# A change to a kernel

A Trainium2 kernel in raw Bass. Each change is traced through the code before it is run; then its result is given, and at the end why.

## The inputs

From the reference program:

~~~python
kernel_name = 'mk_prb_d1_jaxref_r8_4a0a99'
_drawn_inputs = setup_inputs
def setup_inputs(seed: int=0):
    np.random.seed(seed)
    _w = jnp.asarray
    def _L0_attn_setup():
        import jax, jax.numpy as jnp
        import numpy as np
        import math
        B, T, D = (4, 512, 128)
        H, DK, DV, C = (8, 128, 128, 64)
        def _rms_norm(x, eps=1e-06):
            return x * jax.lax.rsqrt(jnp.mean(x * x, axis=-1, keepdims=True) + eps)
        key = jax.random.key(seed)
        ks = jax.random.split(key, 7)
        s = 0.02
        return {'x': jax.random.normal(ks[0], (B, T, D), jnp.float32), 'Wq': jax.random.normal(ks[1], (H * DK, D), jnp.float32) * s, 'Wk': jax.random.normal(ks[2], (H * DK, D), jnp.float32) * s, 'Wv': jax.random.normal(ks[3], (H * DV, D), jnp.float32) * s, 'Wg': jax.random.normal(ks[4], (H, D), jnp.float32) * s, 'bg': jnp.full((H,), 3.0, jnp.float32), 'Wo': jax.random.normal(ks[5], (D, H * DV), jnp.float32) * s, 'qk_gain': jnp.asarray(4.0, jnp.float32)}
    _L0_attn_in = _L0_attn_setup()
    def _L0_ffn_setup():
        import jax, jax.numpy as jnp
        import numpy as np
        N, T, D = (4, 512, 128)
        NUM_EXPERTS = 8
        EXPERT_CAP = 2.0
        MLP_RATIO = 4
        HIDDEN = MLP_RATIO * D
        key = jax.random.key(seed)
        k1, k2, k3, k4 = jax.random.split(key, 4)
        x = jax.random.normal(k1, (N, T, D), dtype=jnp.float32)
        gate_w = jax.random.truncated_normal(k2, -2.0, 2.0, (D, NUM_EXPERTS), dtype=jnp.float32) * 0.02
        w1 = jax.random.normal(k3, (NUM_EXPERTS, D, HIDDEN), dtype=jnp.float32) * 0.02
        w2 = jax.random.normal(k4, (NUM_EXPERTS, HIDDEN, D), dtype=jnp.float32) * 0.02
        return {'x': x, 'gate_w': gate_w, 'w1': w1, 'w2': w2}
    _L0_ffn_in = _L0_ffn_setup()
    _d = {'L0_attn_x': _L0_attn_in['x'], 'L0_attn_Wq': _L0_attn_in['Wq'], 'L0_attn_Wk': _L0_attn_in['Wk'], 'L0_attn_Wv': _L0_attn_in['Wv'], 'L0_attn_Wg': _L0_attn_in['Wg'], 'L0_attn_bg': _L0_attn_in['bg'], 'L0_attn_Wo': _L0_attn_in['Wo'], 'L0_attn_qk_gain': _L0_attn_in['qk_gain'], 'L0_ffn_gate_w': _L0_ffn_in['gate_w'], 'L0_ffn_w1': _L0_ffn_in['w1'], 'L0_ffn_w2': _L0_ffn_in['w2']}
    _x0 = _d['L0_attn_x']
    _d['L0_attn_x'] = jax.random.normal(jax.random.fold_in(jax.random.key(seed), 1), (8, 256, 128), dtype=_x0.dtype)
    del _x0
    return _d
def setup_inputs(seed=0):
    import zlib
    import numpy as np
    out = dict(_drawn_inputs(seed))
    spreads = {'L0_attn_bg': (3.0, 0.6)}
    factors = {'L0_attn_Wg': 35.011, 'L0_ffn_gate_w': 8.0, 'L0_ffn_w1': 8.0, 'L0_ffn_w2': 8.0}
    for name, (base, spread) in spreads.items():
        noise = np.random.default_rng([zlib.crc32(name.encode()), seed]).standard_normal(out[name].shape)
        drawn = base * np.exp(spread * noise) if base else spread * noise
        out[name] = jnp.asarray(drawn.astype(out[name].dtype))
    for name, factor in factors.items():
        out[name] = (out[name] * factor).astype(out[name].dtype)
    return out
~~~

## The kernel

This version passes the check below. Parts that the changes do not touch are left out, as marked.

~~~python
import math
import concourse.bass as bass
from concourse import mybir
from contextlib import ExitStack
def norm_attention_and_expert_choice_ffn_kernel(
    nc: bass.Bass,
    x: bass.AP,
    Wq: bass.AP,
    Wk: bass.AP,
    Wv: bass.AP,
    Wg: bass.AP,
    bg: bass.AP,
    Wo: bass.AP,
    qk_gain: bass.AP,
    gate_w: bass.AP,
    w1: bass.AP,
    w2: bass.AP,
    out: bass.AP,
):
    fp32 = mybir.dt.float32
    fp32r = mybir.dt.float32r
    fp16 = mybir.dt.float16
# ... lines 23 to 25 left out
    ALU = mybir.AluOpType
    ACT = mybir.ActivationFunctionType
    AX = mybir.AxisListType
    ds = bass.ds
    P = 128
    B, T, D = x.shape
    HT = T // P
    NT = B * HT
    H = Wg.shape[0]
    C = 64
    G = 4
    GW = G * P
    E = gate_w.shape[1]
    F = w1.shape[2]
    FT = F // P
    K = 2 * T // E
    BP = B * K // P
    TOPS = 8
    LN_EPS, RMS_EPS = 1e-5, 1e-6
    NEG = -1.0e30
    TINY = 1.0e-15
    UNIT = 2.0 * P
    assert D == P and HT == 2 and T == 4 * C and H == 2 * G and 2 * K == P and B * E == 64 and E == H
    def bc(ap, *shape):
        return ap.broadcast_to(list(shape))
    ctx = ExitStack()
    with ctx:
        def sb(name, shape, dt=fp32):
            return ctx.enter_context(nc.sbuf_tensor(name, shape, dt))
        def sem(name):
            return ctx.enter_context(nc.semaphore(name))
        def sems(name, n):
            return [sem(f"{name}{i}") for i in range(n)]
        bank = [ctx.enter_context(nc.psum_tensor(f"bank{i}", [P, 512], fp32)) for i in range(8)]
# ... lines 60 to 83 left out
        later = sb("later", [P, P])
        whole = sb("whole", [P, P])
# ... lines 86 to 90 left out
        left = sb("left", [B * E, T])
        emask = sb("emask", [B * E, E])
        NSLOT = B * K
# ... lines 94 to 96 left out
        with ExitStack() as c1:
            def sb1(name, shape, dt=fp32):
                return c1.enter_context(nc.sbuf_tensor(name, shape, dt))
            def sem1(name):
                return c1.enter_context(nc.semaphore(name))
# ... lines 102 to 128 left out
            DVE_TILES = 11
# ... lines 130 to 143 left out
            def _(sp):
                x_v = x.rearrange("b (h p) d -> p (b h) d", p=P)
                for m in range(4):
                    sp.dma_start(x_in[:, 4 * m:4 * m + 4, :], x_v[:, 4 * m:4 * m + 4, :]).then_inc(load_x[m], 16)
                sp.dma_start(wq_in[:, :, :], Wq.rearrange("(h p) d -> p h d", p=P)).then_inc(load_q, 16)
                sp.dma_start(wk_in[:, :, :], Wk.rearrange("(h p) d -> p h d", p=P)).then_inc(load_k, 16)
                sp.dma_start(wo_in[:, :], Wo).then_inc(load_o, 16)
                sp.dma_start(wv_in[:, :, :], Wv.rearrange("(h p) d -> p h d", p=P)).then_inc(load_v, 16)
                for loaded in (*load_x, load_q, load_k, load_o, load_v):
                    sp.wait_ge(loaded, 16)
                sp.wait_ge(load_g, 16)
                sp.wait_ge(load_s, 48)
# ... lines 156 to 158 left out
                def done(ins):
                    nonlocal n
                    n += 1
                    ins.then_inc(made, 1)
                    pool.wait_ge(made, n)
# ... lines 164 to 189 left out
                def done(name, ins):
                    nonlocal n
                    n += 1
                    assert act_at[name] == n, name
                    ins.then_inc(a, 1)
# ... lines 195 to 198 left out
                def weight_hi(w, j):
                    name = f"{'qk'[w]}{j}"
                    act.wait_ge(pe_s, pe_at[name])
                    dst = proj_w[:, w, 0, j * GW:(j + 1) * GW]
                    if w:
                        done(name, act.activation(dst, bank[2 + 2 * w + j][:, :], ACT.Copy))
                    else:
                        act.wait_ge(d, dve_at["sign"])
                        done(name, act.activation(dst, bank[2 + 2 * w + j][:, :], ACT.Copy, scale=sign[:, 0:1]))
# ... lines 208 to 228 left out
                def done(name, ins):
                    nonlocal n
                    n += 1
                    assert pe_at[name] == n, name
                    ins.then_inc(pe_s, 1)
# ... lines 234 to 256 left out
            def _(dve):
                n = 0
                def done(name, ins):
                    nonlocal n
                    n += 1
                    assert dve_at[name] == n, (name, n)
                    ins.then_inc(d, 1)
                def after(name):
                    dve.wait_ge(d, dve_at[name])
                done("zero", dve.memset(mv[:, :, :], 0.0))
                dve.wait_ge(load_g, 16)
                done("sign0", dve.tensor_scalar(sign[:, :], gain_in[:, :], 0.0, 2.0, ALU.is_ge, ALU.mult))
                after("sign0")
                done("sign", dve.tensor_scalar(sign[:, :], sign[:, :], -1.0, None, ALU.add))
                after("sign")
                done("gain_abs", dve.tensor_tensor(gain_abs[:, :], gain_in[:, :], sign[:, :], ALU.mult))
                after("gain_abs")
                done("cross_c", dve.tensor_scalar(cross_c[:, :], gain_abs[:, :], 1.0 / (UNIT * UNIT), None, ALU.mult))
                done("score_c0", dve.tensor_scalar(score_c[:, :], gain_abs[:, :], TINY, None, ALU.max))
                after("score_c0")
                done("score_c", dve.tensor_scalar(score_c[:, :], score_c[:, :], 1.0 / (math.sqrt(P) * UNIT * UNIT), None,
                                                  ALU.mult))
# ... lines 279 to 281 left out
                done("bmask", dve.reduce_sum(bmask[:, :], rows, AX.X))
                after("bmask")
                done("pick", dve.tensor_copy(pick_b[:, :, :], bc(bmask[:, :].unsqueeze(2), B * E, B, P)))
                dve.wait_ge(made, 4)
                done("tok_row", dve.tensor_copy(tok_row[:, :], row_i[:, :]))
                done("tok_col", dve.tensor_copy(tok_col[:, :], col_i[:, :]))
                for t in range(NT):
                    if t % 4 == 0:
                        dve.wait_ge(load_x[t // 4], 16)
                    done(f"st{t}", dve.bn_stats(stats[:, t, :], x_in[:, t, :]))
                after(f"st{NT - 1}")
                for t in range(NT):
                    done(f"mv{t}", dve.bn_aggr(mv[:, t, :], stats[:, t, :]))
                after(f"mv{NT - 1}")
                done("var", dve.tensor_scalar(var[:, :], mv[:, :, 1], LN_EPS, None, ALU.add))
                dve.wait_ge(a, act_at["rs"])
                done("nw1", dve.tensor_tensor(nw[:, :], rs[:, :], rs[:, :], ALU.mult))
                after("nw1")
                done("nw2", dve.tensor_tensor(nw[:, :], nw[:, :], var[:, :], ALU.mult))
                after("nw2")
                done("nw3", dve.tensor_scalar(nw[:, :], nw[:, :], -0.5, 1.5, ALU.mult, ALU.add))
                after("nw3")
                done("rstd", dve.tensor_tensor(rstd[:, :], rs[:, :], nw[:, :], ALU.mult))
                after("rstd")
                done("shift", dve.scalar_tensor_tensor(out=shift[:, :], in0=mv[:, :, 0], scalar=-1.0, in1=rstd[:, :],
                                                       op0=ALU.mult, op1=ALU.mult))
# ... lines 308 to 310 left out
                for w, name in enumerate("qk"):
                    for j in range(2):
# ... lines 313 to 315 left out
                        if w:
                            done(f"{name}{j}", dve.tensor_tensor(lo, src[:, :], hi, ALU.subtract))
                        else:
                            done(f"{name}{j}", dve.scalar_tensor_tensor(out=lo, in0=src[:, :], scalar=sign[:, 0:1],
                                                                        in1=hi, op0=ALU.mult, op1=ALU.subtract))
# ... lines 321 to 326 left out
        NB = 4
        FIND = 8
        with ExitStack() as c2:
            def sb2(name, shape, dt=fp32):
                return c2.enter_context(nc.sbuf_tensor(name, shape, dt))
            def sem2(name):
                return c2.enter_context(nc.semaphore(name))
            def sems2(name, n):
                return [sem2(f"{name}{i}") for i in range(n)]
# ... lines 336 to 353 left out
            top_t = sb2("top_t", [B * E, 2, K])
            qk = [sb2(f"qk{i}", [P, NB, GW]) for i in range(2)]
            junk = sb2("junk", [P, NB, G, P], bf16)
            ssq = [sb2(f"ssq{i}", [P, NB * G]) for i in range(2)]
            ms = sb2("ms", [P, NB * G])
            eps_c = sb2("eps_c", [P, NB * G])
            three_c = sb2("three_c", [P, NB * G])
            lms = sb2("lms", [P, NB * G])
            r0 = sb2("r0", [P, NB * G])
            nt = sb2("nt", [P, NB * G])
            vS = [sb2(f"vS{i}", [P, HT, GW]) for i in range(2)]
            qT = [sb2(f"qT{i}", [P, 2, G, T], fp16) for i in range(2)]
# ... lines 366 to 371 left out
            AT = sb2("AT", [P, G, 3, P])
# ... lines 373 to 375 left out
            pj = sems2("projected", 6)
            sq = sems2("squared", NB)
            raw = sems2("raw_copied", NB)
            vcp = sems2("v_copied", 2)
            mean = sems2("mean_sq", 2)
            lnm = sems2("ln_mean", 2)
            rsq = sems2("rsqrt", 2)
            newt = sem2("newton")
            nrm = sems2("normalised", 2)
            tr = sems2("transposed", NB)
            hi_s = sems2("hi_copied", NB)
            lo_s = sems2("lo_copied", NB)
            cross_s = sems2("cross_scores", 2)
            diag_s = sem2("chunk_scores")
# ... lines 390 to 402 left out
            early_pe = sem2("early_pe")
            early_act = sem2("early_act")
            early_dve = sem2("early_dve")
            pe_n = {name: n + 1 for n, name in enumerate(["logits", "n0", "n1", "decay", "probsT"])}
            act_n = {name: n + 1 for n, name in enumerate(["zexp", "zln", "gexp", "n0", "n1", "decay2", "decay3"])}
            dve_n = {name: n + 1 for n, name in enumerate(["z", "zn", "za", "gmax", "gsh", "logg", "gsum", "ginv",
                                                           "probs", "n0", "n1", "decay", "left"])}
            slots = sem2("slots_turned")
            asked = sem2("tokens_spread")
# ... lines 412 to 416 left out
            PJB = [bank[0], bank[1], bank[6]]
            TRB = [bank[2], bank[3]]
            DB, XB, OB = bank[4], bank[5], bank[7]
            block = c2.enter_context(nc.Block())
            @block.sync
            def _(sp):
                src = xT_all[:, :, :, :].bitcast(fp32).rearrange("p b c t -> p b (c t)")
                dst = xs[:, :, :].bitcast(fp32).rearrange("p c t -> p (c t)")
                sp.dma_start(dst, src[:, 2, :]).then_inc(xs_loaded, 16)
                sp.wait_ge(early_pe, pe_n["n1"])
                sp.dma_start(w1_in[:, :, :], w1.rearrange("e d f -> d e f")).then_inc(experts_s, 16)
                sp.dma_start(w2_in[:, :, :], w2.rearrange("e (f p) d -> p (e f) d", p=P)).then_inc(experts_s, 16)
                with sp.Fori(3, B) as b:
                    sp.wait_ge(pj[5], 2 * b)
                    sp.dma_start(dst, src[:, ds(b, 1), :].rearrange("p o t -> p (o t)")).then_inc(xs_loaded, 16)
                sp.wait_ge(xs_loaded, 16 * (B - 2))
                sp.wait_ge(experts_s, 32)
            @block.tensor
            def _(pe):
                def project(b, g, k, fresh=False):
                    u = 2 * b + g
                    if isinstance(b, int) and b < 2:
                        x_T = xT_all[:, b, :, :]
                    else:
                        pe.wait_ge(xs_loaded, 16 * (b - 1))
                        x_T = xs[:, :, :]
                    tile, w = (k // 2, k % 2) if k < NB else (k - NB, 2)
                    if k >= 3:
                        pe.wait_ge(raw[k - 3], u + 1)
                    elif not fresh:
                        pe.wait_ge((raw[3], vcp[0], vcp[1])[k], u)
                    for n, (a_, b_) in enumerate(((1, 0), (0, 1), (0, 0))):
                        mm = pe.matmul(PJB[k % 3][:, :], x_T[:, a_, tile * P:(tile + 1) * P],
                                       proj_w[:, w, b_, g * GW:(g + 1) * GW], start=(n == 0), stop=(n == 2))
                    mm.then_inc(pj[k], 1)
                def turn(b, g, k, fresh=False):
                    u = 2 * b + g
                    pe.wait_ge(nrm[k // 2], u + 1)
                    if k >= 2:
                        pe.wait_ge(lo_s[k - 2], u + 1)
                    elif not fresh:
                        pe.wait_ge(lo_s[k + 2], u)
                    for h in range(G):
                        mm = pe.transpose(TRB[k % 2][:, h * P:(h + 1) * P], qk[g][:, k, h * P:(h + 1) * P], ident[:, :])
                    mm.then_inc(tr[k], 1)
                PARTS = ((1, 0), (0, 1), (0, 0))
                def cross(b, g, n, fresh=False):
                    u = 2 * b + g
                    if n == 0:
                        pe.wait_ge(lo_s[NB - 1], u + 1)
                        if not fresh:
                            pe.wait_ge(crossed[1], u)
                    else:
                        pe.wait_ge(crossed[0], u + 1)
                    for hh in range(2):
                        h, o = 2 * n + hh, hh * T
                        for m, (a_, b_) in enumerate(PARTS):
                            pe.matmul(XB[:, o:o + 3 * C], kT[g][:, a_, h, 0:P], qT[g][:, b_, h, C:T],
                                      start=(m == 0), stop=(m == 2))
                        for m, (a_, b_) in enumerate(PARTS):
                            mm = pe.matmul(XB[0:C, o + 3 * C:o + T], kT[g][:, a_, h, P:P + C], qT[g][:, b_, h, 3 * C:T],
                                           start=(m == 0), stop=(m == 2))
                    mm.then_inc(cross_s[n], 1)
                def chunk(b, g, fresh=False):
                    if not fresh:
                        pe.wait_ge(at_s, 2 * b + g)
                    pe.matmul(DB[:, :], ident_b[:, :], causal_b[:, :, :].rearrange("p j s -> p (j s)"), start=True,
                              stop=False, skip_group_check=True)
                    for h in range(G):
                        for t in range(HT):
                            for c in range(2):
                                o = t * P + c * C
                                for m, (a_, b_) in enumerate(PARTS):
                                    mm = pe.matmul(DB[c * C:(c + 1) * C, (h * HT + t) * C:(h * HT + t + 1) * C],
                                                   qT[g][:, a_, h, o:o + C], kT[g][:, b_, h, o:o + C],
                                                   start=False, stop=(m == 2), skip_group_check=True)
                    mm.then_inc(diag_s, 1)
                def turn_attn(b, g):
                    pe.wait_ge(attn_s, 2 * b + g + 1)
                    for h in range(G):
                        mm = pe.transpose(DB[:, h * P:(h + 1) * P], ex[:, h * HT:(h + 1) * HT, :].rearrange("p t s -> p (t s)"),
                                          ident[:, :])
                    mm.then_inc(ta, 1)
                def values(b, g, h, fresh=False):
                    u = 2 * b + g
                    if h == 0:
# ... lines 503 to 511 left out
                    if h == G - 1:
                        mm.then_inc(av, 1)
                def step(b, g, first=False, last=False, fresh1=False):
                    nb, ng = (b, 1) if g == 0 else (b + 1, 0)
                    pb, pg = (b, 0) if g == 1 else (b - 1, 1)
                    if not last:
                        project(nb, ng, 0)
                    turn(b, g, 1, first)
                    if not last:
                        project(nb, ng, 1)
                    if not last:
                        project(nb, ng, 2)
                    turn(b, g, 2)
                    if not first:
                        turn_attn(pb, pg)
                    turn(b, g, 3)
                    if not last:
                        project(nb, ng, 3)
                        project(nb, ng, 4)
                    if not first:
                        for h in range(G):
                            values(pb, pg, h, fresh1)
                    if not last:
                        project(nb, ng, 5)
                    cross(b, g, 0, first)
                    chunk(b, g, first)
                    if not last:
                        turn(nb, ng, 0)
                    cross(b, g, 1)
                def ask(j, k, first=False):
                    if first:
                        pe.wait_ge(raw[3] if k == 0 else vcp[0], 2 * B)
                    else:
                        pe.wait_ge(spread, 2 * j + k - 1)
                    pe.matmul(bank[k][:, :], pick_b[:, ds(2 * j + k, 1), :].rearrange("p o t -> p (o t)"),
                              tok_spread[:, :], start=True, stop=True).then_inc(asked, 1)
                def gather(j, k, first=False):
                    b = 2 * j + k
                    pe.wait_ge(hot, b + 1)
                    if not first:
                        pe.wait_ge(gath_l, b - 1)
                    for n, (rows, t) in enumerate(((xn_l, 0), (xn_l, 1), (xn_h, 0), (xn_h, 1))):
                        mm = pe.matmul(bank[2 + k][:, :], rows[:, ds(HT * b + t, 1), :].rearrange("p o d -> p (o d)"),
                                       onehot[k][:, t, :], start=(n == 0), stop=(n == 3))
                    mm.then_inc(gath, 1)
                def router_logits():
                    for t in range(NT):
                        mm = pe.matmul(DB[:, t * (H + E):(t + 1) * (H + E)], xT[:, t * P:(t + 1) * P], gates_w[:, :],
                                       start=True, stop=True)
                    mm.then_inc(early_pe, 1)
                def value_weights():
                    for j in range(2):
                        for h in range(G):
                            mm = pe.matmul((XB, OB)[j][:, h * P:(h + 1) * P], wv_in[:, G * j + h, :],
                                           wo_T[:, G * j + h, :], start=True, stop=True)
                        mm.then_inc(early_pe, 1)
                def log_decays():
                    pe.wait_ge(early_dve, dve_n["logg"])
                    by_tile = logg[:, :, :].rearrange("p (b t) h -> p t b h", t=HT)
                    BH = B * H
                    pe.matmul(TRB[1][:, 0:BH], later[:, :], by_tile[:, 0], start=True, stop=True)
                    pe.matmul(TRB[1][:, BH:2 * BH], later[:, :], by_tile[:, 0], start=True, stop=False)
                    pe.matmul(TRB[1][:, BH:2 * BH], whole[:, :], by_tile[:, 1], start=False, stop=True)\
                      .then_inc(early_pe, 1)
                def turn_probs():
                    pe.wait_ge(early_dve, dve_n["probs"])
                    for t in range(HT):
                        mm = pe.transpose(TRB[0][0:B * E, t * P:(t + 1) * P],
                                          probs[:, t, :, :].rearrange("p b e -> p (b e)"), ident[:, :])
                    mm.then_inc(early_pe, 1)
                for k in range(3):
                    project(0, 0, k, fresh=True)
                router_logits()
                project(0, 0, 3, fresh=True)
                value_weights()
                log_decays()
                turn_probs()
                pe.wait_ge(early_dve, dve_n["left"])
                pe.wait_ge(early_act, act_n["decay3"])
                project(0, 0, 4, fresh=True)
                project(0, 0, 5, fresh=True)
                turn(0, 0, 0, fresh=True)
                step(0, 0, first=True)
                step(0, 1, fresh1=True)
                step(1, 0)
                with pe.Fori(1, B - 1) as j:
                    step(j, 1)
                    step(j + 1, 0)
                step(B - 1, 1, last=True)
                pe.wait_ge(topk, FIND * (K // TOPS) + 2)
                pe.wait_ge(vcp[1], 2 * B)
                pe.transpose(bank[6][:, 0:B * E], top[:, :, :].rearrange("p a k -> p (a k)"), ident[0:B * E, 0:B * E])
                pe.transpose(bank[6][:, 64:64 + B * E], top_t[:, :, :].rearrange("p a k -> p (a k)"),
                             ident[0:B * E, 0:B * E]).then_inc(slots, 1)
                pe.wait_ge(topk, FIND * (K // TOPS) + 3)
                pe.wait_ge(rows_s, 2 * B)
                ask(0, 0, first=True)
                ask(0, 1, first=True)
                for k in range(2):
                    ask(1, k)
# ... lines 612 to 625 left out
            def _(act):
                def square(b, g, k, fresh=False):
                    u = 2 * b + g
                    act.wait_ge(pj[k], u + 1)
                    if not fresh:
                        act.wait_ge(sq[k], u)
                        act.wait_ge(nrm[k // 2], u - 1)
                    for h in range(G):
                        ins = act.activation(junk[:, k, h, :], PJB[k % 3][:, h * P:(h + 1) * P], ACT.Square,
                                             accum_out=ssq[g][:, k * G + h:k * G + h + 1])
                    ins.then_inc(sq[k], 1)
                def rsqrt(b, g, t):
                    u = 2 * b + g
                    cols = slice(t * 2 * G, (t + 1) * 2 * G)
                    act.wait_ge(mean[t], u + 1)
                    act.activation(lms[:, cols], ms[:, cols], ACT.Ln, scale=1.0 / P).then_inc(lnm[t], 1)
                    act.wait_ge(lnm[t], u + 1)
                    act.activation(r0[:, cols], lms[:, cols], ACT.Exp, scale=-0.5).then_inc(rsq[t], 1)
                def hi(b, g, k):
                    dst = (qT, kT)[k % 2][g][:, 0, :, (k // 2) * P:(k // 2 + 1) * P]
                    act.wait_ge(tr[k], 2 * b + g + 1)
                    act.activation(dst, TRB[k % 2][:, :].rearrange("p (h t) -> p h t", h=G), ACT.Copy)\
                       .then_inc(hi_s[k], 1)
                def value(b, g, t, fresh=False):
                    u = 2 * b + g
                    act.wait_ge(pj[NB + t], u + 1)
                    if not fresh:
                        act.wait_ge(av, u - 1)
                    act.activation(vS[g][:, t, :], PJB[1 + t][:, :], ACT.Copy).then_inc(vcp[t], 1)
                def exps(b, g):
                    act.wait_ge(shifted, 2 * b + g + 1)
                    act.activation(ex[:, :, :], sc[:, :, :], ACT.Exp, scale=score_c[:, 0:1]).then_inc(exped, 1)
                def attn_T(b, g):
                    act.wait_ge(ta, 2 * b + g + 1)
                    for t in range(HT):
                        for c in range(2):
                            rows = slice(c * C, (c + 1) * C)
                            ins = act.activation(AT[rows, :, t, rows],
                                                 DB[t * C:(t + 1) * C, :].rearrange("p (h c) -> p h c", h=G)[:, :, rows],
                                                 ACT.Copy)
                    ins.then_inc(at_s, 1)
                def step(b, g, first=False, last=False, fresh=False):
                    nb, ng = (b, 1) if g == 0 else (b + 1, 0)
                    pb, pg = (b, 0) if g == 1 else (b - 1, 1)
                    hi(b, g, 0)
                    if not first:
                        exps(pb, pg)
                    if not last:
                        square(nb, ng, 0, fresh)
                    hi(b, g, 1)
                    if not last:
                        square(nb, ng, 1, fresh)
                        rsqrt(nb, ng, 0)
                    if not first:
                        attn_T(pb, pg)
                    hi(b, g, 2)
                    hi(b, g, 3)
                    if not last:
                        square(nb, ng, 2, fresh)
                        square(nb, ng, 3, fresh)
                        value(nb, ng, 0, fresh)
                        rsqrt(nb, ng, 1)
                        value(nb, ng, 1, fresh)
                def copy_tokens(j, k, first=False):
                    act.wait_ge(asked, 2 * j + k + 1)
                    if not first:
                        act.wait_ge(hot, 2 * j + k - 1)
                    act.activation(tok_bc[k][:, :], bank[k][:, :], ACT.Copy).then_inc(spread, 1)
                def gathered_hi(j, k):
                    b = 2 * j + k
                    act.wait_ge(gath, b + 1)
                    act.activation(picked[0][:, :, ds(K * b, K)], bank[2 + k][:, :].rearrange("p (e s) -> p e s", e=E),
                                   ACT.Copy).then_inc(gath_h, 1)
                act.preload_act_table_set("natural_log_exp_and_others")
                def router_exps():
                    act.wait_ge(early_dve, dve_n["za"])
                    act.activation(za[:, :, :], za[:, :, :], ACT.Exp, scale=-1.0).then_inc(early_act, 1)
                    act.wait_ge(early_act, act_n["zexp"])
                    act.activation(za[:, :, :], za[:, :, :], ACT.Ln, bias=1.0).then_inc(early_act, 1)
                    act.wait_ge(early_dve, dve_n["gsh"])
                    act.activation(gsh[:, :, :], gsh[:, :, :], ACT.Exp).then_inc(early_act, 1)
                def value_weights_hi():
                    for j in range(2):
                        act.wait_ge(early_pe, pe_n[f"n{j}"])
                        act.activation(proj_w[:, 2, 0, j * GW:(j + 1) * GW], (XB, OB)[j][:, :], ACT.Copy)\
                           .then_inc(early_act, 1)
                def decays():
                    act.wait_ge(early_pe, pe_n["decay"])
                    for k in range(2):
                        act.activation(decay[:, :, :, k].rearrange("p b h -> p (b h)"),
                                       TRB[1][:, k * B * H:(k + 1) * B * H], ACT.Exp, scale=-1.0).then_inc(early_act, 1)
                square(0, 0, 0, fresh=True)
                square(0, 0, 1, fresh=True)
                rsqrt(0, 0, 0)
                square(0, 0, 2, fresh=True)
                router_exps()
                square(0, 0, 3, fresh=True)
                value_weights_hi()
                rsqrt(0, 0, 1)
                decays()
                for t in range(HT):
                    value(0, 0, t, fresh=True)
                step(0, 0, first=True, fresh=True)
                act.wait_ge(s_zero, 3)
                step(0, 1)
                step(1, 0)
                with act.Fori(1, B - 1) as j:
                    step(j, 1)
                    step(j + 1, 0)
                step(B - 1, 1, last=True)
                exps(B - 1, 1)
                for k in range(2):
                    copy_tokens(0, k, first=True)
                for k in range(2):
                    copy_tokens(1, k)
                    gathered_hi(0, k)
                attn_T(B - 1, 1)
# ... lines 743 to 789 left out
            def _(dve):
                def raw_copy(b, g, k):
                    dve.wait_ge(sq[k], 2 * b + g + 1)
                    dve.tensor_copy(qk[g][:, k, :], PJB[k % 3][:, :]).then_inc(raw[k], 1)
                def lo(b, g, k):
                    cols = slice((k // 2) * P, (k // 2 + 1) * P)
                    w = (qT, kT)[k % 2][g]
                    dve.wait_ge(hi_s[k], 2 * b + g + 1)
                    dve.tensor_tensor(w[:, 1, :, cols], TRB[k % 2][:, :].rearrange("p (h t) -> p h t", h=G),
                                      w[:, 0, :, cols], ALU.subtract).then_inc(lo_s[k], 1)
                def softmax_shift(b, g):
                    u = 2 * b + g
                    dve.wait_ge(diag_s, u + 1)
                    scores = DB[:, :].rearrange("p (j s) -> p j s", s=C)
                    dve.tensor_reduce(smax[:, :], scores, AX.X, ALU.max).then_inc(maxed, 1)
                    dve.wait_ge(maxed, u + 1)
                    dve.tensor_tensor(sc[:, :, :], scores, bc(smax[:, :].unsqueeze(2), P, G * HT, C),
                                      ALU.subtract).then_inc(shifted, 1)
                def softmax_norm(b, g):
                    u = 2 * b + g
                    dve.wait_ge(exped, u + 1)
                    dve.reduce_sum(ssum[:, :], ex[:, :, :], AX.X).then_inc(summed, 1)
                    dve.wait_ge(summed, u + 1)
                    dve.reciprocal(sinv[:, :], ssum[:, :]).then_inc(inverted, 1)
                    dve.wait_ge(inverted, u + 1)
                    dve.tensor_tensor(ex[:, :, :], ex[:, :, :], bc(sinv[:, :].unsqueeze(2), P, G * HT, C), ALU.mult)\
                       .then_inc(attn_s, 1)
                def cross_weights(b, g, n):
                    dve.wait_ge(cross_s[n], 2 * b + g + 1)
                    src = XB[:, :].rearrange("p (h t) -> p h t", h=2)
                    heads = slice(2 * n, 2 * n + 2)
                    ends = XB[0:C, :].rearrange("p (h k t) -> p h k t", h=2, t=C)[:, :, 0:4:3, :]
                    dve.tensor_scalar(AT[0:C, heads, 0:2, C:P], ends, cross_c[0:C, 0:1], None, ALU.mult)
                    w = decay[:, ds(b, 1), g * G + 2 * n:g * G + 2 * n + 2, :].rearrange("p o h k -> p (o h) k")
                    dve.tensor_tensor(AT[:, heads, 2, :].rearrange("p h (k t) -> p h k t", k=2),
                                      src[:, :, C:3 * C].rearrange("p h (k t) -> p h k t", k=2),
                                      bc(w.unsqueeze(3), P, 2, 2, C), ALU.mult).then_inc(crossed[n], 1)
                def residual(b):
                    dve.wait_ge(av, 2 * b + 2)
                    rows = x_in[:, ds(HT * b, HT), :].rearrange("p h d -> p (h d)")
                    dve.tensor_tensor(rows, rows, OB[:, 0:T], ALU.add).then_inc(summed_out, 1)
                def find(r):
                    if not isinstance(r, int) or r:
                        dve.wait_ge(topk, FIND * r - 3)
                        dve.tensor_copy(top[:, 0, ds((r - 1) * TOPS, TOPS)], best[:, :]).then_inc(topk, 1)
                        dve.tensor_copy(top_i[:, ds((r - 1) * TOPS, TOPS)], best_i[:, :]).then_inc(topk, 1)
                        dve.tensor_copy(left[:, :], left_next[:, :]).then_inc(topk, 1)
                        dve.wait_ge(topk, FIND * r)
                    dve.tensor_copy(held[:, 0:1], left[:, 0:1]).then_inc(topk, 1)
                    dve.max(best[:, :], left[:, :]).then_inc(topk, 1)
                    dve.wait_ge(topk, FIND * r + 2)
                    dve.tensor_copy(held[:, 1:2], best[:, 0:1]).then_inc(topk, 1)
                    dve.max_index(best_i[:, :], best[:, :], left[:, :]).then_inc(topk, 1)
                    dve.match_replace(left_next[:, :], best[:, :], left[:, :], -1.0).then_inc(topk, 1)
                def onehots(j, k, first=False):
                    b = 2 * j + k
                    dve.wait_ge(spread, b + 1)
                    if not first:
                        dve.wait_ge(gath, b - 1)
                    for t in range(HT):
                        ins = dve.tensor_scalar(onehot[k][:, t, :], tok_bc[k][:, :], tok_col[:, t:t + 1], None,
                                                ALU.is_equal)
                    ins.then_inc(hot, 1)
                def gathered_lo(j, k):
                    b = 2 * j + k
                    dve.wait_ge(gath_h, b + 1)
                    dve.tensor_tensor(picked[1][:, :, ds(K * b, K)],
                                      bank[2 + k][:, :].rearrange("p (e s) -> p e s", e=E),
                                      picked[0][:, :, ds(K * b, K)].bitcast(fp32), ALU.subtract).then_inc(gath_l, 1)
# ... lines 859 to 866 left out
                    dve.tensor_copy(top_t[:, 1, :], top_i[:, :]).then_inc(topk, 1)
                    dve.wait_ge(topk, done + 2)
                    dve.tensor_tensor(
                        tok_spread[:, :].rearrange("p (e k) -> p e k", e=E), bc(top_t[:, 0, :].unsqueeze(1), B * E, E, K),
                        bc(emask[:, :].unsqueeze(2), B * E, E, K), ALU.mult).then_inc(topk, 1)
                def slot_rows():
                    dve.wait_ge(slots, 1)
                    for dst, at in ((slot_gate, 0), (slot_tok, 64)):
                        for odd in range(2):
                            rows = slice(odd * K, (odd + 1) * K)
                            src = bank[6][rows, at:at + B * E].rearrange("p (bp o e) -> p o e bp", o=2, e=E)[:, odd]
                            dve.tensor_scalar(dst[rows, :, :], src, float(T * odd * (at > 0)), None, ALU.add)
                def step(b, g, first=False, last=False):
                    nb, ng = (b, 1) if g == 0 else (b + 1, 0)
                    pb, pg = (b, 0) if g == 1 else (b - 1, 1)
                    if not first:
                        softmax_shift(pb, pg)
                    lo(b, g, 0)
                    if not first:
                        softmax_norm(pb, pg)
                    lo(b, g, 1)
                    if not last:
                        raw_copy(nb, ng, 0)
                    if not last:
                        raw_copy(nb, ng, 1)
                    if not first:
                        cross_weights(pb, pg, 1)
                    if last:
                        find(b)
                        tokens_of_slots()
                    lo(b, g, 2)
                    lo(b, g, 3)
                    if not last:
                        raw_copy(nb, ng, 2)
                        raw_copy(nb, ng, 3)
                        if g == 1:
                            find(b)
                    if g == 0 and not first:
                        residual(pb)
                    cross_weights(b, g, 0)
                def done(ins):
                    ins.then_inc(early_dve, 1)
                def after(name):
                    dve.wait_ge(early_dve, dve_n[name])
                lg = DB[:, 0:NT * (H + E)].rearrange("p (t c) -> p t c", t=NT)
                def gates_and_router():
                    dve.wait_ge(early_pe, pe_n["logits"])
                    done(dve.tensor_tensor(z[:, :, :], lg[:, :, 0:H], bc(bg_in[:, :].unsqueeze(1), P, NT, H), ALU.add))
                    after("z")
                    done(dve.tensor_scalar(zn[:, :, :], z[:, :, :], -1.0, 0.0, ALU.mult, ALU.max))
                    after("zn")
                    done(dve.scalar_tensor_tensor(out=za[:, :, :], in0=zn[:, :, :], scalar=2.0, in1=z[:, :, :],
                                                  op0=ALU.mult, op1=ALU.add))
                    done(dve.tensor_reduce(gmax[:, :], lg[:, :, H:H + E], AX.X, ALU.max))
                    after("gmax")
                    done(dve.tensor_tensor(gsh[:, :, :], lg[:, :, H:H + E], bc(gmax[:, :].unsqueeze(2), P, NT, E),
                                           ALU.subtract))
                def router_probs():
                    dve.wait_ge(early_act, act_n["zln"])
                    done(dve.tensor_tensor(logg[:, :, :], za[:, :, :], zn[:, :, :], ALU.add))
                    dve.wait_ge(early_act, act_n["gexp"])
                    done(dve.reduce_sum(gsum[:, :], gsh[:, :, :], AX.X))
                    after("gsum")
                    done(dve.reciprocal(ginv[:, :], gsum[:, :]))
                    after("ginv")
                    done(dve.tensor_tensor(
                        probs[:, :, :, :].rearrange("p h b e -> p b h e"),
                        gsh[:, :, :].rearrange("p (b h) e -> p b h e", h=HT),
                        bc(ginv[:, :].rearrange("p (b h) -> p b h", h=HT).unsqueeze(3), P, B, HT, E), ALU.mult))
                def early_results():
                    for j in range(2):
                        dve.wait_ge(early_act, act_n[f"n{j}"])
                        cols = slice(j * GW, (j + 1) * GW)
                        done(dve.tensor_tensor(proj_w[:, 2, 1, cols], (XB, OB)[j][:, :],
                                               proj_w[:, 2, 0, cols].bitcast(fp32), ALU.subtract))
                    dve.wait_ge(early_act, act_n["decay3"])
                    flat = decay[:, :, :, :].rearrange("p b h k -> p (b h k)")
                    done(dve.tensor_scalar(flat, flat, cross_c[:, 0:1], None, ALU.mult))
                    dve.wait_ge(early_pe, pe_n["probsT"])
                    done(dve.tensor_copy(left[:, :], TRB[0][0:B * E, 0:T]))
                raw_copy(0, 0, 0)
                raw_copy(0, 0, 1)
                gates_and_router()
                raw_copy(0, 0, 2)
                router_probs()
                raw_copy(0, 0, 3)
                early_results()
                after("left")
                dve.wait_ge(s_zero, 3)
                step(0, 0, first=True)
                step(0, 1)
                step(1, 0)
                with dve.Fori(1, B - 1) as j:
                    step(j, 1)
                    step(j + 1, 0)
                step(B - 1, 1, last=True)
                softmax_shift(B - 1, 1)
                cross_weights(B - 1, 1, 1)
                softmax_norm(B - 1, 1)
                for k in range(2):
                    onehots(0, k, first=True)
                for k in range(2):
                    onehots(1, k)
                    gathered_lo(0, k)
                slot_rows()
                with dve.Fori(1, B // 2 - 1) as j:
# ... lines 973 to 978 left out
        with ExitStack() as c3:
            def sb3(name, shape, dt=fp32):
                return c3.enter_context(nc.sbuf_tensor(name, shape, dt))
            def sem3(name):
                return c3.enter_context(nc.semaphore(name))
            def sems3(name, n):
                return [sem3(f"{name}{i}") for i in range(n)]
# ... lines 986 to 1002 left out
            ACC = bank[0:4]
            UPB = [bank[4], bank[5], bank[6]]
            YB = [bank[7], bank[4]]
# ... lines 1006 to 1008 left out
            def _(sp):
                for m in range(4):
                    sp.wait_ge(res_s, m + 1)
                    sp.dma_start(out_v[:, 4 * m:4 * m + 4, :], x_in[:, 4 * m:4 * m + 4, :]).then_inc(out_s, 16)
                sp.wait_ge(out_s, 64)
            @block.tensor
            def _(pe):
                def ups(e, par, j):
                    pe.wait_ge(w1l_s[par], j + 1)
                    for f in range(FT):
                        if f == 3:
                            pe.wait_ge(gelu[0], e + 1)
                        elif not isinstance(e, int) or e:
                            pe.wait_ge(gelu[f or 3], e)
                        for n, (a_, b_) in enumerate(((1, 0), (0, 1), (0, 0))):
                            mm = pe.matmul(UPB[f % 3][:, :], w1_hl[par][:, a_, f * P:(f + 1) * P],
                                           picked[b_][:, ds(e, 1), :].rearrange("p o s -> p (o s)"),
                                           start=(n == 0), stop=(n == 2))
                        mm.then_inc(up[f], 1)
                def downs(e, par, j, last=False):
                    pe.wait_ge(gelu[FT - 1], e + 1)
                    y_bank = YB[last]
                    if (not isinstance(e, int) or e) and not last:
                        pe.wait_ge(gated, e)
                    for s in range(BP):
                        for f in range(FT):
                            mm = pe.matmul(y_bank[:, s * D:(s + 1) * D], hid[par][:, f, s * P:(s + 1) * P],
                                           w2_in[:, ds(FT * e + f, 1), :].rearrange("p o d -> p (o d)"), start=(f == 0), stop=(f == FT - 1))
                    mm.then_inc(down, 1)
                def scatter(e, par, first=False, last=False):
                    pe.wait_ge(y_lo, e + 1)
                    pe.wait_ge(back_s, BP * e + BP)
                    for s in range(BP):
                        for n in (1, 0):
                            mm = pe.matmul(ACC[s][:, :], y_hl[par][:, n, s, :], back[par][:, s, :],
                                           start=(first and n == 1), stop=True, skip_group_check=True)
                        if last:
                            mm.then_inc(scat, 1)
                    if not last:
                        mm.then_inc(scat, 1)
# ... lines 1049 to 1074 left out
            def _(act):
                def gelus(j, first=False):
                    for par in range(2):
                        e = 2 * j + par
                        for f in range(FT):
                            act.wait_ge(up[f], e + 1)
                            if f == 0 and not first:
                                act.wait_ge(down, e - 1)
                            act.activation(hid[par][:, f, :], UPB[f % 3][:, :], ACT.Gelu_apprx_tanh)\
                               .then_inc(gelu[f], 1)
# ... lines 1085 to 1091 left out
            def _(dve):
                def split_w1(par, j):
                    dve.wait_ge(up[FT - 1], 2 * j + par - 1)
                    src = w1_in[:, ds(2 * j + par, 1), :].rearrange("p o f -> p (o f)")
                    dve.tensor_copy(w1_hl[par][:, 0, :], src).then_inc(w1h_s[par], 1)
                    dve.wait_ge(w1h_s[par], j + 1)
                    dve.tensor_tensor(w1_hl[par][:, 1, :], src, w1_hl[par][:, 0, :].bitcast(fp32),
                                      ALU.subtract).then_inc(w1l_s[par], 1)
                def expert(e, par, j, peel=False, last=False, bank_y=YB[0]):
                    for s in range(BP):
                        if s == 0 and not peel:
# ... lines 1103 to 1129 left out
_INS = ['L0_attn_x', 'L0_attn_Wq', 'L0_attn_Wk', 'L0_attn_Wv', 'L0_attn_Wg', 'L0_attn_bg', 'L0_attn_Wo',
        'L0_attn_qk_gain', 'L0_ffn_gate_w', 'L0_ffn_w1', 'L0_ffn_w2']
_OUTS = [((8, 256, 128), 'float32')]
def kernel(**inputs):
# ... lines 1134 to 1136 left out
    from concourse.bass_utils import run_bass_kernel_spmd as _run
    nc = _bacc.Bacc("TRN2", target_bir_lowering=False, num_devices=1)
    arrays, args = {}, []
    for name in _INS:
# ... lines 1141 to 1144 left out
        args.append(nc.dram_tensor(f"in_{name}_dram", a.shape, _mybir.dt.from_np(a.dtype), kind="ExternalInput").ap())
    for i, (shape, dtype) in enumerate(_OUTS):
        dt = _mybir.dt.from_np(_np.dtype(dtype))
        args.append(nc.dram_tensor(f"out_{i}_dram", shape, dt, kind="ExternalOutput").ap())
# ... lines 1149 to 1153 left out
~~~

## The check

Each version is built for the chip and then run in the instruction-level simulator with its race detector on. The run must end, and the outputs must be finite and agree with the reference within bounds. A version can fail by a data race, a semaphore race, a deadlock, NaN or inf, wrong values, a read of memory that it has not written, or a refusal by the build. The simulator fills memory that was never written with NaN and refuses most reads of bytes that still belong to an earlier tile. The race detector takes semaphore waits and drains, with what follows from them, as order. Queue order serves between TensorE's matmuls and transposes, except in the row-tile case below; on another engine it does not order a compute instruction's write after an earlier compute instruction's read, whatever the distance. It also counts as data races, when nothing orders them, two engines on one PSUM bank and 32-partition quadrant, reads included; two matmuls from different row tiles of one tiling mode into one bank and quadrant; and two Pool instructions in which different Q7 cores both read or both write the same 16 partitions, the cores being counted from each operand's start partition. A wait on an engine's compute instruction covers its earlier compute instructions. Most reads of SBUF or PSUM bytes last written under another tensor's name are refused, padding included.

## Change 1, to the kernel above

~~~diff
--- before.py
+++ after.py
@@ -480,6 +480,9 @@
                 def chunk(b, g, fresh=False):
                     if not fresh:
                         pe.wait_ge(at_s, 2 * b + g)
+                    else:
+                        pe.wait_ge(early_act, act_n["decay3"])
+                        pe.wait_ge(early_dve, dve_n["left"])
                     pe.matmul(DB[:, :], ident_b[:, :], causal_b[:, :, :].rearrange("p j s -> p (j s)"), start=True,
                               stop=False, skip_group_check=True)
                     for h in range(G):
@@ -569,28 +572,26 @@
                     pe.wait_ge(early_dve, dve_n["logg"])
                     by_tile = logg[:, :, :].rearrange("p (b t) h -> p t b h", t=HT)
                     BH = B * H
-                    pe.matmul(TRB[1][:, 0:BH], later[:, :], by_tile[:, 0], start=True, stop=True)
-                    pe.matmul(TRB[1][:, BH:2 * BH], later[:, :], by_tile[:, 0], start=True, stop=False)
-                    pe.matmul(TRB[1][:, BH:2 * BH], whole[:, :], by_tile[:, 1], start=False, stop=True)\
+                    pe.matmul(DB[:, 0:BH], later[:, :], by_tile[:, 0], start=True, stop=True)
+                    pe.matmul(DB[:, BH:2 * BH], later[:, :], by_tile[:, 0], start=True, stop=False)
+                    pe.matmul(DB[:, BH:2 * BH], whole[:, :], by_tile[:, 1], start=False, stop=True)\
                       .then_inc(early_pe, 1)
                 def turn_probs():
                     pe.wait_ge(early_dve, dve_n["probs"])
                     for t in range(HT):
-                        mm = pe.transpose(TRB[0][0:B * E, t * P:(t + 1) * P],
+                        mm = pe.transpose(DB[0:B * E, (1 + t) * P:(2 + t) * P],
                                           probs[:, t, :, :].rearrange("p b e -> p (b e)"), ident[:, :])
                     mm.then_inc(early_pe, 1)
-                for k in range(3):
+                for k in range(4):
                     project(0, 0, k, fresh=True)
                 router_logits()
-                project(0, 0, 3, fresh=True)
                 value_weights()
+                turn(0, 0, 0, fresh=True)
                 log_decays()
                 turn_probs()
-                pe.wait_ge(early_dve, dve_n["left"])
-                pe.wait_ge(early_act, act_n["decay3"])
+                pe.wait_ge(early_dve, dve_n["n1"])
                 project(0, 0, 4, fresh=True)
                 project(0, 0, 5, fresh=True)
-                turn(0, 0, 0, fresh=True)
                 step(0, 0, first=True)
                 step(0, 1, fresh1=True)
                 step(1, 0)
@@ -713,15 +714,15 @@
                     act.wait_ge(early_pe, pe_n["decay"])
                     for k in range(2):
                         act.activation(decay[:, :, :, k].rearrange("p b h -> p (b h)"),
-                                       TRB[1][:, k * B * H:(k + 1) * B * H], ACT.Exp, scale=-1.0).then_inc(early_act, 1)
+                                       DB[:, k * B * H:(k + 1) * B * H], ACT.Exp, scale=-1.0).then_inc(early_act, 1)
                 square(0, 0, 0, fresh=True)
                 square(0, 0, 1, fresh=True)
                 rsqrt(0, 0, 0)
                 square(0, 0, 2, fresh=True)
+                square(0, 0, 3, fresh=True)
+                rsqrt(0, 0, 1)
                 router_exps()
-                square(0, 0, 3, fresh=True)
                 value_weights_hi()
-                rsqrt(0, 0, 1)
                 decays()
                 for t in range(HT):
                     value(0, 0, t, fresh=True)
@@ -882,7 +883,9 @@
                     if not first:
                         softmax_shift(pb, pg)
                     lo(b, g, 0)
-                    if not first:
+                    if first:
+                        decays_and_probs()
+                    else:
                         softmax_norm(pb, pg)
                     lo(b, g, 1)
                     if not last:
@@ -903,6 +906,8 @@
                             find(b)
                     if g == 0 and not first:
                         residual(pb)
+                    if first:
+                        after("left")
                     cross_weights(b, g, 0)
                 def done(ins):
                     ins.then_inc(early_dve, 1)
@@ -933,25 +938,23 @@
                         probs[:, :, :, :].rearrange("p h b e -> p b h e"),
                         gsh[:, :, :].rearrange("p (b h) e -> p b h e", h=HT),
                         bc(ginv[:, :].rearrange("p (b h) -> p b h", h=HT).unsqueeze(3), P, B, HT, E), ALU.mult))
-                def early_results():
+                def value_weights_lo():
                     for j in range(2):
                         dve.wait_ge(early_act, act_n[f"n{j}"])
                         cols = slice(j * GW, (j + 1) * GW)
                         done(dve.tensor_tensor(proj_w[:, 2, 1, cols], (XB, OB)[j][:, :],
                                                proj_w[:, 2, 0, cols].bitcast(fp32), ALU.subtract))
+                def decays_and_probs():
                     dve.wait_ge(early_act, act_n["decay3"])
                     flat = decay[:, :, :, :].rearrange("p b h k -> p (b h k)")
                     done(dve.tensor_scalar(flat, flat, cross_c[:, 0:1], None, ALU.mult))
                     dve.wait_ge(early_pe, pe_n["probsT"])
-                    done(dve.tensor_copy(left[:, :], TRB[0][0:B * E, 0:T]))
-                raw_copy(0, 0, 0)
-                raw_copy(0, 0, 1)
+                    done(dve.tensor_copy(left[:, :], DB[0:B * E, P:P + T]))
+                for k in range(NB):
+                    raw_copy(0, 0, k)
                 gates_and_router()
-                raw_copy(0, 0, 2)
                 router_probs()
-                raw_copy(0, 0, 3)
-                early_results()
-                after("left")
+                value_weights_lo()
                 dve.wait_ge(s_zero, 3)
                 step(0, 0, first=True)
                 step(0, 1)
~~~

### Trace

1. Hunks in order.
- `chunk`: with `fresh`, PE waits for `early_act` ≥ 7 (`decay3`) and `early_dve` ≥ 13 (`left`) before writing DB (bank 4).
- `log_decays`: output moves from TRB[1] (bank 3) to DB columns 0..128 (BH = 64).
- `turn_probs`: output moves from TRB[0] (bank 2) to DB partitions 0..63, columns 128..384.
- PE prologue: projections 0..3 first, then logits, value weights, `turn(0,0,0)`, decays, probs. The waits on `left` and `decay3` are replaced by `early_dve` ≥ 11 (`n1`).
- ACT `decays` reads DB. Square 3 and `rsqrt(0,0,1)` move ahead of `router_exps`.
- DVE `step`: the first trip calls `decays_and_probs()` after `lo(0,0,0)`, and `after("left")` before `cross_weights`.
- `early_results` splits in two, `left` is copied from DB, and the four raw copies come first.

2. Counts. pe_n: logits 1, n0 2, n1 3, decay 4, probsT 5. PE increments in that order. act_n: zexp 1, zln 2, gexp 3, n0 4, n1 5, decay2 6, decay3 7, order unchanged. dve_n: z 1, zn 2, za 3, gmax 4, gsh 5, logg 6, gsum 7, ginv 8, probs 9, n0 10, n1 11, decay 12, left 13. The DVE order is still gates, probs, lo weights, decay, left. The counts agree with every wait.

3. Is there a cycle in the new prologue?
- `project(0,0,3)` has k ≥ 3, so it waits for `raw[0]` ≥ 1. That needs `sq[0]`, which needs `pj[0]`, already issued. Bank 0 is free by then.
- ACT: square 0, square 1, then `rsqrt(0,0,0)` needs `mean[0]`. `normalise` is left out, so its waits are not traced.
- Square 2 and square 3 need `pj[2]` and `pj[3]`, which come before any early wait on PE.
- DVE raw copies 0..3 need only `sq[0..3]`. Square 3 follows rsqrt 0, and now precedes `router_exps`, so it does not depend on `za`.
- DVE gates need logits. ACT `router_exps` needs `za` and `gsh`. DVE `router_probs` needs `zln` and `gexp`.
- `turn(0,0,0)` waits for `nrm[0]` ≥ 1, produced by the left-out `normalise`. Rsqrt 0 and raw copies 0 and 1 do not depend on later PE work.
- PE waits for logg, then probs, then n1. n1 needs act n1, which needs pe n1 (3), issued earlier.
- DVE `lo(0,0,0)` needs `hi_s[0]`. ACT `hi(0,0,0)` follows `decays` and `value` 0 and 1, which need `pj[4]` and `pj[5]`. Those need dve n1, `raw[1]` and `raw[2]`, all earlier than `lo` on DVE.
- `chunk` needs `left`, issued before `lo` 1..3, which `cross(0,0,0)` has already waited for.

No cycle appears among the printed lines.

4. Do the new DB writes overwrite the logits before DVE has read them? `lg` spans NT·(H+E) = 16·16 = 256 columns. It is read by `z` (1), `gmax` (4) and `gsh` (5). `log_decays` starts with `pe.wait_ge(early_dve, dve_n["logg"])`, value 6, which covers all three. `turn_probs` waits for 9. Both writes come after the last read of `lg`.

5. Written bits in DB. The first matmul with `start=True` writes columns 0..64. The second, also `start=True`, clears the bank's bits and writes 64..128. The third accumulates on 64..128, where the second set the bits. The data in 0..64 stays, since the Trainium skill, "PSUM — Partial Sum Buffer", states that the start flag clears bits and leaves data. The fp32 transposes write 128..256 and 256..384, disjoint from the decays. DVE reads `DB[0:64, 128:384]`, which has shape [64, 256] like `left`. Shapes and values hold, and 384 ≤ 512.

6. Do PE's transposes and ACT's decay reads meet in bank 4?
- `log_decays` increments `early_pe` to 4 on its last matmul.
- ACT `decays` has one wait, `act.wait_ge(early_pe, pe_n["decay"])`, value 4. It then reads `DB[:, 0:64]` and `DB[:, 64:128]` on all 128 partitions, so all four quadrants.
- PE's next instructions are `pe.wait_ge(early_dve, dve_n["probs"])` and two transposes into `DB[0:64, 128:384]`, quadrants 0 and 1.

Does PE's wait order the transposes after the reads? `probs` (9) follows DVE's waits on `early_act` 2 and 3 only. That covers `gexp`, and not `decay2` (6) or `decay3` (7). Earlier PE waits are `raw[0]`, `nrm[0]` and logg. None can cover `decays`, because `decays` itself waits for PE's count 4, and `probs` has no dependence on it.

Does anything order ACT's reads after the transposes? ACT would need `early_pe` ≥ 5. Its earlier waits on other engines are `early_pe` 2, 3 and 4, `early_dve` 3 and 5, `pj[0..3]`, and the `mean` semaphores. Could `mean` carry probsT? Rsqrt 0 and 1 now precede `router_exps`, which must finish before `logg`, so both precede `log_decays`. They cannot carry count 5.

In the passing code the decays sat in bank 3 and the transposes in bank 2, so no wait was needed. Both are now in bank 4, quadrants 0 and 1, with a TensorE write and a ScalarE read unordered in either direction. The columns are disjoint, but the Trainium skill, "PSUM — Partial Sum Buffer", states that two engines on one bank and quadrant collide even on disjoint columns. The check counts this as a data race. The missing order holds on every schedule.

7. DVE's read of `left` from DB. It follows `wait_ge(early_act, decay3)` and `wait_ge(early_pe, probsT)`, so it is ordered after both ACT's reads and PE's writes. `chunk(0,0)` then writes DB behind the two new waits, which closes that reuse.

8. Removed PE waits on `left` and `decay3`.
- They guarded TRB[0] and TRB[1] against the early readers. Neither bank is now used early, so `turn(0,0,0)` and `turn(0,0,1)` are first writers in this phase.
- They also covered `proj_w[:, 2, 1]` for projections 4 and 5. The new wait on n1 (11) covers both lo halves and, through DVE's waits on act n0 and n1, the hi halves.
- The same wait frees XB for `cross(0,0,0)` and OB for `values`, whose body is partly left out.
- Projections 4 and 5 reuse banks 1 and 6 behind `raw[1]` and `raw[2]`.

9. DVE same-engine order for `decay` and `left`. `cross_weights(0,0,0)` reads `decay`, scaled at count 12. `after("left")` waits for 13 just before it. `find(0)` first runs in `step(0,1)`, later than that wait. The scaling itself waits for `decay3`. Both reads see written data.

10. Bank 2 during the prologue: `turn(0,0,0)` writes it, ACT reads it behind `tr[0]`, and DVE reads it behind `hi_s[0]`. `turn(0,0,2)` waits for `lo_s[0]`. The chain is complete.

11. Weighing. No deadlock, build refusal or unwritten read shows in the printed lines. One fault is certain: the transposes of `turn_probs` and the reads of `decays` share bank 4, quadrants 0 and 1, with no semaphore between them (step 6). It is met in the prologue, before any output is written. The forecast is a failure by data race, in the form of a PSUM bank conflict.

Verdict before the run: it fails with a data race (chance of passing: 4 in 100).

### Result

The version failed with a data race.

~~~text
PsumBankConflict: PSUM bank conflict (core 0): Activation READ(bank4) and the earlier PE WRITE(bank4) both use PSUM bank 4, partitions 0-31, and nothing orders them: the earlier instruction is PE instruction #85 and engine Activation is only synchronized with PE instructions through #83.
Prior Instruction I-391 :  PE Matmult out=[dt.float32@bank4_set+256:[[512, 64], [1, 128]]] in=[dt.float32@ident_set:[[128, 128], [1, 128]], dt.float32@probs_set+64:[[128, 128], [1, 64]]] start_tensor_calc=True stop_tensor_calc=True is_transpose=True tile_size=(128, 64) tile_position=(0, 0)  update:S[early_pe]++1
Current Instruction I-1394 : ACT Activation wait:S[early_pe]>=4 out=[dt.float32@decay_set:[[128, 128], [2, 64]]] in=[dt.float32@bank4_set:[[512, 128], [1, 64]], 0, -1, 0] func=ActivationFunctionType.Exp  update:S[early_act]++1
~~~

## Trying a fix

Step 6 found it: PE #85 is the second `turn_probs` transpose (`bank4_set+256`), and the reader is `decays`, whose `early_pe` ≥ 4 reaches only #83. PE must wait for `decay3` before transposing; ACT waiting for `probsT` would also order them, but would delay `decays` behind `probs`.

~~~diff
--- before.py
+++ after.py
@@ -579,4 +579,5 @@
                 def turn_probs():
                     pe.wait_ge(early_dve, dve_n["probs"])
+                    pe.wait_ge(early_act, act_n["decay3"])
                     for t in range(HT):
                         mm = pe.transpose(DB[0:B * E, (1 + t) * P:(2 + t) * P],
~~~

With `early_act` ≥ 7 awaited, both ACT reads of bank 4 end before either transpose starts. No cycle arises: `decays` needs `early_pe` 4, already issued, and follows `router_exps` and `value_weights_hi`, which need nothing from `turn_probs`. No count changes. The `chunk` wait on `decay3` becomes redundant but harmless. The remaining risk is a second fault hidden in the reordered prologue, where `normalise` is left out; steps 3 to 10 make that unlikely. Chance of passing: 88 in 100.

The patched version passed the check.

The run confirms that no PE write of the transposes is now unordered with the two reads of `decays`; a chip did not run it. The patch cures the fault and uses the waits the kernel already counts. It gives up the overlap of the transposes with `decays`, and part of the change: projections 4 and 5 again stand behind `decay3`, as before it. In `chunk` the wait on `decay3` did not become redundant by the patch, as the try says: it was so already, because `chunk` also waits for `left`, and DVE waits for `decay3` before it copies `left`.

## Why change 1 failed

The rule: within one PSUM bank and quadrant, each pair of accesses by two engines needs an order, even when the columns share nothing. Before the change, separate banks made an order between `turn_probs` and `decays` unnecessary. A chip is exposed too (not run): the Trainium skill, "PSUM — Partial Sum Buffer", states that overlapping accesses there raise a collision error and that colliding reads mostly return wrong data.

The trace in hindsight. Step 6 decided it, and its missing order is the one reported. One clause of it is false on recount: `router_exps` need not finish before `logg`, which waits only for `zln` (2), while `gexp` (3) is waited for after it. Rsqrt 0 and 1 still precede `zln` on ScalarE, so the conclusion on `mean` stands. Step 3 rested on the left-out `normalise` for `mean` and `nrm[0]`, and step 8 on the partly left-out `values`. The patched version only adds a wait for a count, so its clean end shows that the failing version had no cycle either. It also bears out the reuse of DB by `left` and `chunk` in step 7.

To carry over. When a change moves two PSUM results into one bank, list each engine's accesses to each quadrant of that bank, reads included, and check that every two accesses by different engines are ordered by waits or by what follows from them. Here the pair without an order was the second result's TensorE writes and the first result's readers.
